# A change to a kernel

A Trainium2 kernel in raw Bass for eight cores. Each change is traced through the code before it is run; then its result is given, and at the end why.

## The inputs

From the reference program:

~~~python
kernel_name = 'mk_prb_d1_jaxref_1024_7b6613'
~~~

The reference program's inputs, by name, type and shape, before any split over the cores:

~~~text
L0_attn_x: float32 [16, 2048, 1024]
L0_attn_wq: float32 [1024, 1024]
L0_attn_wk: float32 [1024, 1024]
L0_attn_wv: float32 [1024, 1024]
L0_attn_wo: float32 [1024, 1024]
L0_attn_pope_bias: float32 [16, 64]
L0_ffn_cn_w1: float32 [1024, 1024]
L0_ffn_cn_b1: float32 [1024]
L0_ffn_cn_w2: float32 [1024, 512]
L0_ffn_cn_b2: float32 [512]
L0_ffn_cn_w3: float32 [512, 256]
L0_ffn_cn_b3: float32 [256]
L0_ffn_cn_w4: float32 [256, 1]
L0_ffn_cn_b4: float32 [1]
L0_ffn_gc_w1: float32 [1024, 512]
L0_ffn_gc_b1: float32 [512]
L0_ffn_gc_w2: float32 [512, 256]
L0_ffn_gc_b2: float32 [256]
L0_ffn_gc_w3: float32 [256, 1]
L0_ffn_gc_b3: float32 [1]
L0_ffn_adaptive_range: float32 [1]
~~~

## The kernel

This version passes the check below. Parts that the changes do not touch are left out, as marked.

~~~python
import numpy as np
import ml_dtypes
import concourse.bass as bass
import concourse.mybir as mybir
from concourse.bass_utils import run_bass_kernel_spmd
F32 = mybir.dt.float32
BF16 = mybir.dt.bfloat16
AF = mybir.ActivationFunctionType
ALU = mybir.AluOpType
AX = mybir.AxisListType
PI = float(np.pi)
S, BATCH, DM, NH = 2048, 2, 1024, 16
D = DM // NH
CK = DM // 128
NP = NH // 2
TB = S // 128
SQC = 1024
QT = 512
NCH = S // QT
C_B1, C_B2, C_B3, C_GB1, C_GB2, C_B4, C_GB3, C_AR, C_POPE, N_SM = 0, 8, 12, 14, 18, 20, 21, 22, 23, 31
class Order:
    def __init__(self):
        self.stages = []
        self.uses = {}
        self.counts = {}
        self.index = {}
        self.place = {}
        self.w = 0
    def add(self, kind, *key, bank=None):
        self.counts[kind] = self.counts.get(kind, 0) + 1
        self.index[(kind,) + key] = self.counts[kind]
        if bank:
            self.uses[bank] = self.uses.get(bank, 0) + 1
            self.place[(kind,) + key] = (bank, self.uses[bank])
        self.stages.append((kind, key))
    def wbank(self):
        self.w += 1
        return f"w{self.w % 2}"
    def nth(self, kind, *key):
        return self.index[(kind,) + key]
    def at(self, kind, *key):
        return self.place[(kind,) + key]
def order_of_work():
    o = Order()
    def qk_unit(s, j, w, ch):
        got = [("qk", s, j, w, ch, c) for c in range(CK)]
        got.append(("qexp", s, j, w, ch))
        got.append(("ln1p", s, j, w, ch))
        if ch % 2:
            got.append(("rope", s, j, w, ch // 2))
        return got
    def v_unit(s, half, tb):
        return [("v", s, half, tb, c) for c in range(CK)] + [("vev", s, half, tb)]
    def put(st):
        first = st[0] in ("qk", "v") and st[-1] == 0
        o.add(*st, bank=o.wbank() if first else None)
    def pv(s, n, later, now):
        j, i = n // 64, n % 64
        key = (s, j, i // 32, i // 16 % 2, i % 16)
        if i % 16 == 0:
            o.add("pvstart", *key[:4], bank="pv0")
            o.uses["pv1"] = o.uses.get("pv1", 0) + 1
        o.add("pv", *key)
        if i % 16 == 15:
            o.add("evac", *key[:4])
            for r in range(4):
                later.append((now + 2 + 2 * r, ("rcp",) + key[:4] + (r,)))
            later.append((now + 10, ("nmul",) + key[:4]))
    def attention(s):
        later = []
        for j in range(NP):
            fills = []
            if j + 1 < NP:
                for u in range(8):
                    fills += qk_unit(s, j + 1, u // 4, u % 4)
                    if j < 4 and u % 2:
                        fills += v_unit(s, 1, 4 * j + u // 2)
            k = 0
            while k < len(fills):
                if fills[k][0] == "ln1p":
                    tail = [fills.pop(k)]
                    if k < len(fills) and fills[k][0] == "rope":
                        tail.append(fills.pop(k))
                    k = min(k + 2, len(fills))
                    fills[k:k] = tail
                    k += len(tail)
                else:
                    k += 1
            side = {}
            if j == 0:
                side.setdefault(0, []).append(("ld_wv", s, 1))
            if j + 2 < NP:
                side.setdefault(0, []).append(("ld_wqk", s, j + 2))
            if j == 0:
                side.setdefault(0, []).append(("ones1", s))
            if j + 1 < NP:
                for r, i in enumerate((11, 13, 14, 28)):
                    side.setdefault(i, []).append(("ktab", s, j + 1, r))
            if j == 1:
                for c, i in enumerate((12, 15, 29, 31, 45, 47, 60, 62)):
                    side.setdefault(i, []).append(("gcsum", s, c))
            if s == 0 and 2 <= j < 6:
                for b in range(4):
                    tb = 4 * (j - 2) + b
                    side.setdefault(0 + 16 * b, []).append(("ldu", tb, 0))
                    side.setdefault(12 + 16 * b, []).append(("stat", 1, tb))
            if s == 0 and j == 6:
                side.setdefault(10, []).append(("rstd", 1))
            if j == NP - 1:
                side.setdefault(0, []).extend([("ld_w1", s), ("ld_wo", s), ("ld_gw1", s)])
                side.setdefault(40, []).append(("gc1", s))
            mm = [k for k, st in enumerate(fills) if st[0] in ("qk", "v")]
            total, given, pos = len(mm), 0, 0
            for i in range(64):
                n = j * 64 + i
                o.add("score", s, j, i // 32, i // 16 % 2, i % 16)
                ahead = 0
                while i % 16 == 2 and ahead < 4 and given < total and n > 2:
                    if fills[pos][0] in ("qk", "v"):
                        given += 1
                        ahead += 1
                    put(fills[pos])
                    pos += 1
                if n >= 2:
                    pv(s, n - 2, later, n)
                for st in side.get(i, ()):
                    if st[0] == "ldu":
                        o.add(*st, bank=f"u{st[1] % 2}")
                    elif st[0] == "gc1":
                        o.add(*st, bank=o.wbank())
                    else:
                        o.add(*st)
                due = [st for t, st in later if t <= n]
                later[:] = [(t, st) for t, st in later if t > n]
                for st in due:
                    o.add(*st)
                target = min(total, -(-total * (i + 1) // 60))
                while given < target or (pos < len(fills) and fills[pos][0] not in ("qk", "v")):
                    if fills[pos][0] in ("qk", "v"):
                        given += 1
                    put(fills[pos])
                    pos += 1
            while pos < len(fills):
                put(fills[pos])
                pos += 1
        for n in (NP * 64 - 2, NP * 64 - 1):
            pv(s, n, later, NP * 64)
        for _, st in later:
            o.add(*st)
    def lnorm(s, tb):
        o.add("lnorm", s, tb)
        o.add("lntr", s, tb, bank=f"s{tb % 2}")
    for s in range(BATCH):
        o.add("ld_wv", s, 0)
# ... lines 155 to 158 left out
        if s == 0:
            for tb in range(6):
                o.add("ldx0", tb, bank=f"l{tb % 6}")
            o.add("stat", 0, 0)
            o.add("stat", 0, 1)
            lnorm(0, 0)
            units = [(w, ch) for ch in range(NCH) for w in (1, 0)]
            late = []
            for t in range(TB):
                if t + 6 < TB:
                    o.add("ldx0", t + 6, bank=f"l{t % 6}")
                if t == 6:
                    o.add("ld_tabs", s)
                if t + 1 < TB:
                    lnorm(0, t + 1)
                if t == 9:
                    o.add("trig")
                    for r in range(4):
                        o.add("ktab", s, 0, r)
                if t >= 1:
                    for st in v_unit(s, 0, t - 1)[:-1]:
                        put(st)
                if t >= 2:
                    o.add("vev", s, 0, t - 2)
                if t + 2 < TB:
                    o.add("stat", 0, t + 2)
                if t in (10, 11, 12, 13):
                    w, half = t % 2, (t - 10) // 2
                    if half == 0:
                        for ch in range(2):
                            for st in qk_unit(s, 0, w, ch):
                                if st[0] == "rope":
                                    late.append(st)
                                else:
                                    put(st)
                if t in (12, 14):
                    o.add(*late.pop(0))
            for st in v_unit(s, 0, TB - 1)[:-1]:
                put(st)
            o.add("vev", s, 0, TB - 2)
            o.add("vev", s, 0, TB - 1)
            for w in (1, 0):
                for ch in (2, 3):
                    for st in qk_unit(s, 0, w, ch):
                        put(st)
            o.add("ld_wqk", s, 1)
            o.add("ld_small")
        else:
            o.add("ld_tabs", s)
            for r in range(4):
                o.add("ktab", s, 0, r)
            late = []
            for u in range(8):
                for st in qk_unit(s, 0, 1 - u // 4, u % 4):
                    if st[0] == "rope":
                        late.append(st)
                    else:
                        put(st)
                if u >= 2:
                    for st in v_unit(s, 0, u - 2):
                        put(st)
                if u % 2 == 0 and late:
                    o.add(*late.pop())
            for tb in range(6, TB):
                for st in v_unit(s, 0, tb):
                    put(st)
                if tb == 6:
                    o.add(*late.pop())
        attention(s)
        for b in range(2):
            o.add("ldx", s, b, bank=f"x{b}")
        if s == 0:
            o.add("ldu", 0, 1, bank="u0")
        o.add("negw", s)
        def unit(kind, q, ob):
            o.add(kind, s, q, ob, bank=o.wbank())
        due, ready = [], [0, 1]
        def flush(first=True):
            def fin1(tb):
                ready.remove(tb)
                o.add("fin1", s, tb)
                if tb + 2 < TB:
                    o.add("ldx", s, tb + 2, bank=f"x{tb % 2}")
            for tb in list(ready):
                if first and ("f4t", s, tb // 4, 2) in o.index:
                    fin1(tb)
            while due and ("fin1", s, due[0]) in o.index:
                tb = due.pop(0)
                o.add("fin2", s, tb)
                o.add("store", s, tb)
                if tb + 2 < TB:
                    ready.append(tb + 2)
        def fill(pool, n):
            for _ in range(min(n, len(pool))):
                kind, *key = pool.pop(0)
                if kind == "wo":
                    tb, h = key
                    while h == 0 and tb - 2 in due:
                        flush()
                    o.add("wo", s, tb, h, bank=f"s{tb % 2}" if h == 0 else None)
                    if h:
                        due.append(tb)
                else:
                    unit(kind, *key)
        def norm(tb):
            o.add("lnorm", 1, tb)
            if tb + 1 < TB:
                o.add("ldu", tb + 1, 1, bank="u0")
        def norm_out(tb, pool):
            if s:
                return
            if pool and pool[0][0] == "wo" and pool[0][2]:
                fill(pool, 1)
            flush()
            o.add("lntr", 1, tb, bank=f"s{tb % 2}")
        def outs(lo, hi):
            return [("wo", h // 2, h % 2) for h in range(2 * lo, 2 * hi)]
        def vu(kind, q, lo=0, hi=CK):
            return [(kind, q, ob) for ob in range(lo, hi)]
        for ob in range(CK):
            unit("u", 0, ob)
            if ob == 4:
                o.add("gca", s)
        def mixed(a, b):
            got = []
            while a or b:
                got += a[:2] + b[:2]
                a, b = a[2:], b[2:]
            return got
        fills = [vu("vv", 0) + vu("u", 1) + vu("vv", 1, 0, 4),
                 vu("vv", 1, 4) + mixed(outs(0, 4), vu("u", 2)) + vu("vv", 2, 0, 2),
                 vu("vv", 2, 2) + mixed(outs(4, 8), vu("u", 3)),
                 vu("vv", 3) + outs(8, 12) + (outs(12, 14) if s else [])]
        for q in range(NCH):
            pool = fills[q]
            extra = len(pool) - 20
            for it in range(3):
                for ob in range(4):
                    o.add("f2", s, q, it, ob, bank=o.wbank())
                if q == 0 and it == 0:
                    o.add("gc2", s, bank="pv1")
                    o.add("gcb", s)
                fill(pool, 1 if it else 2)
                flush()
                o.add("f3", s, q, it, 0, bank=o.wbank())
                fill(pool, 1 if it else 2)
                flush()
                if s == 0 and it:
                    norm_out(4 * q + 2 * it - 2, pool)
                    flush()
                    norm(4 * q + 2 * it - 1)
                o.add("f3", s, q, it, 1, bank=o.wbank())
                if q == 0 and it == 0:
                    o.add("gc3", s, bank="pv1")
                    o.add("gcc", s)
                fill(pool, 1)
                flush()
                if it < 2:
                    o.add("f4b", s, q, it, bank="pv0")
                o.add("f4t", s, q, it, bank="pv1")
                if it < 2:
                    for g in range(4):
                        fill(pool, 1)
                        o.add("mix", s, q, it + 1, g)
                    flush()
                    fill(pool, 1 + it + max(0, extra - it))
                    flush()
                    if s == 0:
                        if it:
                            norm_out(4 * q + 1, pool)
                        flush()
                        norm(4 * q + 2 * it)
                else:
                    fill(pool, len(pool))
                    norm_out(4 * q + 3, pool)
                    flush(q == 3)
        for tb in range(14 if s else 12, TB):
            fill(outs(tb, tb + 1), 2)
            flush()
    return o
def build_program():
    nc = bass.Bass("TRN2", target_bir_lowering=False)
    def inp(name, shape):
        return nc.dram_tensor(name, shape, F32, kind="ExternalInput").ap()
    x_d = inp("x", [BATCH, S, DM])
    wqk_d = inp("wqk", [NP, 128, 2 * CK * 128])
    wv_d = inp("wv", [2, 128, CK * 512])
    wo_d = inp("wo", [128, CK * DM])
    w1_d, w2_d, w3_d = inp("cnw1", [128, CK * DM]), inp("cnw2", [128, CK * 512]), inp("cnw3", [128, 4 * 256])
    w4_d = inp("cnw4", [128, 2 * 128])
    g1_d, g2_d, g3_d = inp("gcw1", [128, CK * 512]), inp("gcw2", [128, 4 * 256]), inp("gcw3", [128, 2 * 128])
    sm_d = inp("small", [128, N_SM])
    out_d = nc.dram_tensor("out", [BATCH, S, DM], F32, kind="ExternalOutput").ap()
    inv = 10000.0 ** (-(np.arange(D, dtype=np.float64) / D))
    fr = np.arange(S, dtype=np.float64)[None, :] * inv[:, None]
    cs, sn = np.cos(fr), np.sin(fr)
    tc_d = nc.inline_tensor(np.concatenate([cs, cs], 0).astype(ml_dtypes.bfloat16), "cosc").ap()
    ts_d = nc.inline_tensor(np.concatenate([sn, sn], 0).astype(ml_dtypes.bfloat16), "sinc").ap()
    ident_d = nc.inline_tensor(np.eye(128, dtype=ml_dtypes.bfloat16), "identc").ap()
    A = nc.alloc_sbuf_tensor
    sm, ident = A("sm", [128, N_SM], F32), A("ident", [128, 128], BF16)
    w3t, gw2t = A("w3t", [128, 4 * 256], BF16), A("gw2t", [128, 4 * 256], BF16)
    w4r, gw3r = A("w4r", [128, 256], BF16), A("gw3r", [128, 256], BF16)
    epsc = A("epsc", [128, 3], F32)
    ang, negb, cosb, sinb, msinb = [A(n, [128, NP], F32) for n in ("ang", "negb", "cosb", "sinb", "msinb")]
    bst = [A(f"bst{i}", [128, 12], F32) for i in range(2)]
    mv = A("mv", [128, BATCH * TB * 2], F32)
    rs = A("rs", [128, BATCH * TB], F32)
    gcv, hgp, hg1, hg2 = A("gcv", [128, CK], F32), A("hgp", [128, 4], F32), A("hg1", [128, 4], BF16), A("hg2", [128, 2], BF16)
    tgf, cA, cB, gtmp = A("tgf", [128, 1], F32), A("cA", [128, 1], F32), A("cB", [128, 1], F32), A("gtmp", [128, 2], F32)
    cb = [A(f"cb{p}", [128, QT], BF16) for p in range(2)]
    tzt = [A(f"tzt{p}", [128, 4], F32) for p in range(2)]
    ct = [[A(f"ct{p}_{it}", [128, 4], F32) for it in range(3)] for p in range(2)]
    cf = [[A(f"cf{p}_{n}", [128, 4], F32) for n in ("m", "al", "be", "m1", "m2", "s", "br", "nbr", "mr", "k1", "k2")] for p in range(2)]
    regions = {}
    top = 0
    for name, size in (("xn", 32), ("ai", 16), ("v0", 24), ("v1", 24), ("qk", 32), ("tab", 24), ("w", 16), ("pt", 6), ("pvs", 8), ("u", 8), ("ex", 8)):
        regions[name] = top
        top += size * 1024
    base, _ = nc.bump_sbuf(top)
    def R(name, region, at, width, dtype):
        return nc.alloc_sbuf_tensor_at(name, [128, width], dtype, offset=base + regions[region] + at)
    K = 1024
    xn = R("xn", "xn", 0, CK * S, BF16)
    ai = [R(f"ai{j}", "ai" if j < 4 else "v0", (j % 4) * 4 * K, S, BF16) for j in range(NP)]
    V = [R("V0", "v0", 0, TB * 768, BF16), R("V1", "v1", 0, TB * 768, BF16)]
    lx = [R(f"lx{i}", "v1", i * 4 * K, DM, F32) for i in range(6)]
    xt = [R(f"xt{i}", "v1", i * 8 * K, DM, F32) for i in range(2)]
    yt = [R(f"yt{i}", "v1", i * 8 * K + 4 * K, DM, F32) for i in range(2)]
    nw1 = R("nw1", "v1", 16 * K, 4 * DM, BF16)
    qe = [[R(f"qe{p}_{h}", "qk", p * 16 * K + h * 4 * K, S, BF16) for h in range(2)] for p in range(2)]
    ke = [[R(f"ke{p}_{h}", "qk", p * 16 * K + 8 * K + h * 4 * K, S, BF16) for h in range(2)] for p in range(2)]
    gw1 = R("gw1", "qk", 0, CK * 512, F32)
    h1 = [R("h1A", "v0", 16 * K, CK * QT, BF16), R("h1B", "qk", 0, CK * QT, BF16)]
    h2, h3 = R("h2", "qk", 8 * K, 4 * QT, BF16), R("h3", "qk", 12 * K, 2 * QT, BF16)
    tz = R("tz", "qk", 14 * K, QT, F32)
    ut_ = [R("ua", "qk", 16 * K, CK * QT, BF16), R("ub", "pvs", 0, CK * QT, BF16)]
    vt_ = [R("va", "qk", 24 * K, CK * QT, BF16), R("vb", "ex", 0, CK * QT, BF16)]
    mx = [R("mx0", "pt", 4 * K, 2 * QT, BF16), R("mx1", "u", 4 * K, 2 * QT, BF16)]
    alb = R("alb", "u", 6 * K, QT, BF16)
    Tc, Ts = R("Tc", "tab", 0, S, BF16), R("Ts", "tab", 4 * K, S, BF16)
    TcK, TsK = R("TcK", "tab", 8 * K, S, BF16), R("TsK", "tab", 12 * K, S, BF16)
    mag = [R(f"mag{i}", "tab", (16 + 2 * i) * K, 1024, BF16) for i in range(2)]
    etmp = R("etmp", "tab", 20 * K, 1024, F32)
    woT = R("woT", "tab", 0, CK * DM, BF16)
    w2t = R("w2t", "tab", 16 * K, CK * 512, BF16)
    wqk = [R(f"wqk{i}", "w", i * 4 * K, 2 * CK * 128, BF16) for i in range(2)]
    wvt = R("wvt", "w", 8 * K, CK * 512, BF16)
    w1t = R("w1t", "w", 0, CK * DM, BF16)
    pt = [R(f"pt{i}", "pt", i * 2 * K, SQC, BF16) for i in range(3)]
    xnb = [R(f"xnb{i}", "pt", i * 2 * K, DM, BF16) for i in range(2)]
    stg, rec = R("stg", "pvs", 0, SQC, F32), R("rec", "pvs", 4 * K, SQC, F32)
    ut = [R(f"ut{i}", "u", i * 4 * K, DM, F32) for i in range(2)]
    ps_s = [nc.alloc_psum_tensor(f"ps_s{i}", [128, 1024], F32) for i in range(2)]
    ps_pv = [nc.alloc_psum_tensor(f"ps_pv{i}", [128, 512], F32) for i in range(2)]
    ps_w = [nc.alloc_psum_tensor(f"ps_w{i}", [128, 512], F32) for i in range(2)]
    o = order_of_work()
    nth, at = o.nth, o.at
    LAST = TB * 4 * NP
# ... lines 418 to 424 left out
    sem = {n: nc.alloc_semaphore(n) for n in names}
    def pw(bank):
        return ps_w[int(bank[1])]
    def pe_program(pe):
        def free(bank, n):
            if n > 1:
                pe.wait_ge(sem[f"{bank}_free"], n - 1)
        pe.wait_ge(sem["ident_ld"], 16)
        for kind, key in o.stages:
            if kind == "lntr":
                s, tb = key
                bank, n = at(kind, *key)
                pe.wait_ge(sem["lnorm_done"], nth("lnorm", s, tb))
                free(bank, n)
                dst = ps_s[tb % 2].bitcast(BF16)
# ... lines 440 to 442 left out
            elif kind == "v":
                s, half, tb, c = key
                bank, n = at("v", s, half, tb, 0)
                if c == 0:
                    if tb == 0:
                        pe.wait_ge(sem["wv_ld"], 16 * nth("ld_wv", s, half))
                    if half == 0:
                        b, k = at("lntr", s, tb)
                        pe.wait_ge(sem[f"{b}_free"], k)
                    free(bank, n)
# ... lines 453 to 456 left out
            elif kind == "qk":
                s, j, w, ch, c = key
                bank, n = at("qk", s, j, w, ch, 0)
                if c == 0:
                    pe.wait_ge(sem[f"wqk_ld{j % 2}"], 16 * (s * 4 + j // 2 + 1))
                    if j == 0:
                        for tb in (4 * ch + 2, 4 * ch + 3):
                            b, k = at("lntr", s, tb)
                            pe.wait_ge(sem[f"{b}_free"], k)
                    free(bank, n)
# ... lines 467 to 470 left out
            elif kind == "score":
                s, j, hh, sq, blk = key
                n = nth("score", *key)
                if hh == 0 and sq == 0 and blk == 0:
                    pe.wait_ge(sem["rope_done"], max(nth("rope", s, j, w, 1) for w in range(2)))
                    if j == 0:
                        for b in range(2):
# ... lines 478 to 485 left out
            elif kind == "pv":
                s, j, hh, sq, blk = key
                n = nth("pv", *key)
                pe.wait_ge(sem["exp_done"], n)
                if blk == 0 and hh == 0 and sq == 0 and j % 4 == 0:
                    pe.wait_ge(sem["ones_done"], 2 * s + 1 + j // 4)
                if hh == 0 and sq == 0 and j in (0, 4):
                    b, k = v_bank[(s, j // 4, blk)]
                    pe.wait_ge(sem[f"{b}_free"], k)
                _, use = at("pvstart", s, j, hh, sq)
                at_v = blk * 768 + j % 4 * 192 + hh * 64
                for m in range(2):
                    if blk == 0:
                        free(f"pv{m}", use if m == 0 else use + pv1_off[s])
                    mm = pe.matmul(ps_pv[m][:], V[j // 4][:, at_v:at_v + 128], pt[(n - 1) % 3][:, m * 512:(m + 1) * 512],
                                   start=(blk == 0), stop=(blk == TB - 1))
                    if blk == TB - 1 and m == 0:
                        mm.then_inc(sem["pv0_full"], 1)
                if blk == TB - 1:
# ... lines 505 to 529 left out
            elif kind == "gc3":
# ... lines 531 to 535 left out
                mm.then_inc(sem["pv1_full"], 1)
            elif kind in ("u", "vv"):
                s, q, ob = key
                bank, n = at(kind, *key)
                if q == 0 and ob == 0:
                    pe.wait_ge(sem["w1_ld"], 16 * (s + 1)) if kind == "u" else pe.wait_ge(sem["negw_done"], s + 1)
                free(bank, n)
                for k in range(CK):
                    t = k if kind == "u" else (k + 4) % CK
                    if kind == "vv" and 2 <= t < 6:
                        lhs = nw1[:, (t - 2) * DM + ob * 128:(t - 2) * DM + (ob + 1) * 128]
                    else:
# ... lines 548 to 550 left out
            elif kind == "f2":
                s, q, it, ob = key
                bank, n = at(kind, *key)
                if ob == 0 and q == 0 and it == 0:
                    pe.wait_ge(sem["w2_ld"], 16 * (s + 1))
                free(bank, n)
                for k in range(CK):
                    if ob == 0 and it and k in (0, 4, 6):
                        pe.wait_ge(sem["mixg_done"], 2 * nth("mix", s, q, it, max(1, k // 2)))
                    if ob == 0 and it == 0 and k in (0, CK - 1):
                        for kk in ((CK - 3, CK - 2) if k == 0 else (k,)):
                            hb, hn = at("u", s, q, kk)
# ... lines 563 to 578 left out
            elif kind in ("f4b", "f4t"):
# ... lines 580 to 593 left out
                mm.then_inc(sem[f"{bank}_full"], 1)
            elif kind == "wo":
                s, tb, h = key
                bank, n = at("wo", s, tb, 0)
                if h == 0:
                    if tb == 0:
# ... lines 600 to 608 left out
    for kind, key in o.stages:
        if (kind,) + key in o.place:
            b, n = at(kind, *key)
            gone[b] = n
            if kind == "v":
                v_bank[key[:3]] = (b, n)
        if kind == "score" and key[1:] == (0, 0, 0, 0):
            s_used[(kind,) + key] = (gone["s0"], gone["s1"])
        if kind == "pvstart" and key[1:] == (0, 0, 0):
            pv1_off[key[0]] = gone.get("pv1", 0) + 1 - gone["pv0"]
    def act_program(act):
# ... lines 620 to 625 left out
        for kind, key in o.stages:
            if kind == "stat" and key[0] == 0 or kind == "rstd":
                if kind == "stat":
                    s, tb = key
                    lo, hi, need = tb, tb + 1, nth("stat", s, tb)
                else:
                    lo, hi, need = TB, 2 * TB, nth("stat", 1, TB - 1)
                act.wait_ge(sem["mv_done"], need)
                act.activation(rs[:, lo:hi], mv[:, 2 * lo + 1:2 * hi:2], AF.Ln, bias=epsc[:, 0:1], scale=1.0).then_inc(sem["rln_done"], 1)
                n_rln += 1
                act.wait_ge(sem["rln_done"], n_rln)
                act.activation(rs[:, lo:hi], rs[:, lo:hi], AF.Exp, bias=0.0, scale=-0.5).then_inc(sem["rs_done"], 1)
            elif kind == "lntr":
                s, tb = key
                bank, n = at(kind, *key)
# ... lines 641 to 689 left out
            elif kind == "u":
# ... lines 691 to 694 left out
                act.copy(ut_[q % 2][:, ob * QT:(ob + 1) * QT], pw(bank)[:]).then_inc(sem[f"{bank}_free"], 1)
            elif kind == "vv":
                s, q, ob = key
                bank, n = at(kind, *key)
# ... lines 699 to 722 left out
            elif kind == "f4t":
# ... lines 724 to 728 left out
                act.activation(tzt[q % 2][:], ps_pv[1][:, 0:4], AF.Tanh, bias=gtmp2[:], scale=0.5).then_inc(sem["pv1_free"], 1)
            elif kind == "fin1":
                s, tb = key
                q, b, i = tb // 4, tb % 4, tb % 2
                n = nth(kind, *key)
                sc, k1, k2 = [cf[q % 2][k][:, b:b + 1] for k in (5, 9, 10)]
                act.wait_ge(sem["coef_done"], s * NCH + q + 1)
                act.wait_ge(sem[f"x{i}_ld"], 16 * at("ldx", s, tb)[1])
                if at("ldx", s, tb)[1] > 1:
                    act.wait_ge(sem[f"out{i}_st"], 16 * (at("ldx", s, tb)[1] - 1))
                act.activation(yt[i][:, 0:256], xt[i][:, 0:256], AF.Identity, bias=k1, scale=sc)
                act.activation(yt[i][:, 256:768], xt[i][:, 256:768], AF.Identity, bias=k2, scale=sc)
# ... lines 741 to 743 left out
    for kind, key in o.stages:
        if kind == "pvstart":
            pv1_uses.append(at(kind, *key)[1] + pv1_off[key[0]])
    mix_steps = {}
    for kind, key in o.stages:
        if kind == "mix":
            mix_steps[key] = nth(kind, *key)
    def prev_chunk(s, q):
        return (s, q - 1) if q else (s - 1, NCH - 1)
    def dve_program(v):
        v.memset(epsc[:, 0:1], 1e-5)
# ... lines 755 to 757 left out
        v.wait_ge(sem["small_ld"], 16)
        v.tensor_scalar(ang[:], sm[:, C_POPE:C_POPE + NP], 0.0, -2 * PI, ALU.min, ALU.max).then_inc(sem["ang_done"], 1)
        v.wait_ge(sem["ang_done"], 2)
        v.tensor_scalar(gtmp[:, 0:1], sm[:, C_GB3:C_GB3 + 1], 0.5, None, ALU.mult)
# ... lines 762 to 764 left out
        for kind, key in o.stages:
# ... lines 766 to 771 left out
            elif kind == "ktab":
# ... lines 773 to 776 left out
                if r == 0:
                    if j == 0:
                        v.wait_ge(sem["tabs_ld"], 32 * (s + 1))
                    else:
                        v.wait_ge(sem["rope_done"], max(nth("rope", s, j - 1, w, 1) for w in range(2)))
                    v.tensor_scalar(TcK[:], Ts[:], msinb[:, j:j + 1], None, ALU.mult).then_inc(sem["ktab_done"], 1)
                elif r == 1:
# ... lines 784 to 790 left out
            elif kind == "stat":
                s, tb = key
                n = nth(kind, *key)
                src = ut[tb % 2] if s else lx[tb % 6]
                b, k = at("ldu", tb, 0) if s else at("ldx0", tb)
                v.wait_ge(sem[f"{b}_ld"], 16 * k)
                if n > 2:
# ... lines 798 to 801 left out
                v.bn_aggr(mv[:, 2 * (s * TB + tb):2 * (s * TB + tb) + 2], bst[n % 2][:]).then_inc(sem["mv_done"], 1)
            elif kind == "lnorm":
                s, tb = key
                n = nth(kind, *key)
# ... lines 806 to 809 left out
                if s:
                    b, c = at("ldu", tb, 1)
                    v.wait_ge(sem[f"{b}_ld"], 16 * c)
                if n > 2:
                    ps, ptb = divmod(n - 3, TB)
                    b, c = at("lntr", ps, ptb)
                    v.wait_ge(sem[f"{b}_full"], c)
                v.tensor_scalar(xnb[tb % 2][:], src[:], mv[:, 2 * k:2 * k + 1], rs[:, k:k + 1], ALU.subtract, ALU.mult).then_inc(sem["lnorm_done"], 1)
# ... lines 818 to 823 left out
            elif kind == "rope":
# ... lines 825 to 830 left out
                dst = (ke if w else qe)[j % 2]
                c0 = half * 1024
                for hh in range(2):
                    lo = hh * 64
                    v.tensor_mul(dst[hh][0:64, c0:c0 + 1024], mag[n % 2][lo:lo + 64, :], cs_[lo:lo + 64, c0:c0 + 1024])
                    op = v.tensor_mul(dst[hh][64:128, c0:c0 + 1024], mag[n % 2][lo:lo + 64, :], sn_[lo:lo + 64, c0:c0 + 1024])
                op.then_inc(sem["rope_done"], 1)
            elif kind == "evac":
# ... lines 839 to 847 left out
            elif kind == "rcp":
                s, j, hh, sq, r = key
                _, use = at("pvstart", s, j, hh, sq)
                v.wait_ge(sem["pv0_free"], use) if r < 2 else v.wait_ge(sem["pv1_free"], use + pv1_off[s])
                lo, hi = hh * 64, 64 - hh * 64
                v.reciprocal(rec[lo:lo + 64, r * 256:(r + 1) * 256], stg[hi:hi + 64, r * 256:(r + 1) * 256]).then_inc(sem["rcp_done"], 1)
            elif kind == "nmul":
                s, j, hh, sq = key
                n = nth(kind, *key)
                lo = hh * 64
                for m in range(2):
                    v.wait_ge(sem["rcp_done"], 4 * n - 2 + 2 * m)
                    v.tensor_mul(ai[j][lo:lo + 64, sq * SQC + m * 512:sq * SQC + (m + 1) * 512], stg[lo:lo + 64, m * 512:(m + 1) * 512],
                                 rec[lo:lo + 64, m * 512:(m + 1) * 512]).then_inc(sem["nmul_done"], 1)
            elif kind == "gcsum":
                s, c = key
                for tb in (TB - 2, TB - 1):
                    b, k = at("lntr", s, tb)
                    v.wait_ge(sem[f"{b}_free"], k)
                v.reduce_sum(gcv[:, c:c + 1], xn[:, c * S:(c + 1) * S], axis=AX.X).then_inc(sem["gcsum_done"], 1)
# ... lines 868 to 897 left out
            elif kind == "f4t":
# ... lines 899 to 903 left out
                if it == 2:
                    m, al, be, m1, m2, sc, br, nbr, mr, k1, k2 = cf[q % 2]
                    c1, c2, c3 = ct[q % 2]
                    b0 = s * TB + 4 * q
                    rq, mq = rs[:, b0:b0 + 4], mv[:, 2 * b0:2 * b0 + 8:2]
                    if s * NCH + q >= 2:
                        v.wait_ge(sem["twist_done"], 4 * (s * NCH + q - 1))
                    v.wait_ge(sem["ct_done"], k)
                    def step(op):
                        op.then_inc(sem["coef_step"], 1)
                    e = 11 * (s * NCH + q)
                    step(v.tensor_mul(m[:], c1[:], c2[:]))
                    step(v.tensor_add(be[:], c1[:], c2[:]))
                    step(v.tensor_mul(mr[:], mq, rq))
                    v.wait_ge(sem["coef_step"], e + 2)
                    step(v.tensor_scalar(al[:], m[:], -1.0, 1.0, ALU.mult, ALU.add))
                    step(v.tensor_mul(m1[:], c3[:], be[:]))
                    v.wait_ge(sem["coef_step"], e + 4)
                    step(v.tensor_mul(m2[:], c3[:], al[:]))
                    v.wait_ge(sem["coef_step"], e + 6)
                    step(v.tensor_sub(al[:], al[:], m1[:]))
                    step(v.tensor_add(be[:], be[:], m2[:]))
                    v.wait_ge(sem["coef_step"], e + 8)
# ... lines 927 to 940 left out
            elif kind == "mix":
# ... lines 942 to 951 left out
                if it == 1:
                    for ob in (2 * g, 2 * g + 1):
                        b, k = at("vv", s, q, ob)
                        v.wait_ge(sem[f"{b}_free"], k)
                    c_ = cb[0][:].unsqueeze(1).broadcast_to([128, 2, QT])
                    m2 = mx[g % 2][:].rearrange("p (a t) -> p a t", a=2)
                    if nth("mix", s, q, 1, 0) > 1 or g >= 2:
                        k = nth("mix", s, q, 1, g - 2) if g >= 2 else nth("mix", *prev_chunk(s, q), 1, g + 2)
                        v.wait_ge(sem["mixg_done"], 2 * k)
# ... lines 961 to 963 left out
                else:
# ... lines 965 to 971 left out
                    v.tensor_add(u2, u2, v2).then_inc(sem["mix_done"], 1)
            elif kind == "fin1":
                s, tb = key
                q, b, i = tb // 4, tb % 4, tb % 2
# ... lines 976 to 982 left out
            elif kind == "fin2":
                s, tb = key
                i = tb % 2
                bank, k = at("wo", s, tb, 0)
                v.wait_ge(sem["twist_done"], nth("fin1", s, tb))
                v.wait_ge(sem[f"{bank}_full"], k)
                v.tensor_add(yt[i][:], ps_s[tb % 2][:], yt[i][:]).then_inc(sem[f"{bank}_free"], 1)
    def pool_program(pool):
        for kind, key in o.stages:
            if kind == "ld_wv":
# ... lines 993 to 996 left out
                elif s:
                    b, n = at("vv", s - 1, NCH - 1, CK - 1)
                    pool.wait_ge(sem[f"{b}_full"], n)
                pool.dma_start(wvt[:], wv_d[half]).then_inc(sem["wv_ld"], 16)
            elif kind == "ld_wqk":
# ... lines 1002 to 1006 left out
                elif s:
                    b, n = at("vv", s - 1, NCH - 1, CK - 1)
                    pool.wait_ge(sem[f"{b}_full"], n)
                pool.dma_start(wqk[j % 2][:], wqk_d[j]).then_inc(sem[f"wqk_ld{j % 2}"], 16)
            elif kind == "vones":
                (s,) = key
                if s:
                    b, n = at("wo", s - 1, TB - 1, 0)
                    pool.wait_ge(sem[f"{b}_full"], n)
                pool.memset(V[0][:].rearrange("p (b x d) -> p b x d", x=3, d=64)[:, :, 1, :], 1.0).then_inc(sem["ones_done"], 1)
# ... lines 1017 to 1021 left out
            elif kind == "ones1":
# ... lines 1023 to 1025 left out
                else:
                    for i in range(2):
                        pool.wait_ge(sem[f"out{i}_st"], 16 * at("ldx", s - 1, TB - 2 + i)[1])
                pool.memset(V[1][:].rearrange("p (b x d) -> p b x d", x=3, d=64)[:, :, 1, :], 1.0).then_inc(sem["ones_done"], 1)
            elif kind == "ld_w1":
# ... lines 1031 to 1039 left out
    def sp_program(sp):
        for kind, key in o.stages:
# ... lines 1042 to 1050 left out
            elif kind == "ld_tabs":
                (s,) = key
                if s:
                    b, n = at("wo", s - 1, TB - 1, 0)
                    sp.wait_ge(sem[f"{b}_full"], n)
                sp.dma_start(Tc[:], tc_d).then_inc(sem["tabs_ld"], 16)
                sp.dma_start(Ts[:], ts_d).then_inc(sem["tabs_ld"], 16)
            elif kind == "ldu":
                tb, again = key
                b, n = at(kind, *key)
                if again:
                    if tb:
                        sp.wait_ge(sem["lnorm_done"], nth("lnorm", 1, tb - 1))
                    else:
                        sp.wait_ge(sem["mv_done"], nth("stat", 1, TB - 1))
# ... lines 1066 to 1068 left out
            elif kind == "ld_gw1":
                (s,) = key
                sp.wait_ge(sem["score_full"], nth("score", s, NP - 2, 1, 1, TB - 1))
                sp.dma_start(gw1[:], g1_d).then_inc(sem["gw1_ld"], 16)
            elif kind == "ldx":
                s, tb = key
                b, n = at(kind, *key)
                if tb < 2:
                    sp.wait_ge(sem["pv1_full"], pv1_uses[4 * NP * (s + 1) - 1])
                else:
                    sp.wait_ge(sem["twist_done"], nth("fin1", s, tb - 2))
                sp.dma_start(xt[tb % 2][:], x_d[s, tb * 128:(tb + 1) * 128, :]).then_inc(sem[f"{b}_ld"], 16)
            elif kind == "store":
                s, tb = key
                b, n = at("wo", s, tb, 0)
                sp.wait_ge(sem[f"{b}_free"], n)
                sp.dma_start(out_d[s, tb * 128:(tb + 1) * 128, :], yt[tb % 2][:]).then_inc(sem[f"out{tb % 2}_st"], 16)
        for i in range(2):
            sp.wait_ge(sem[f"out{i}_st"], 16 * o.uses[f"x{i}"])
    with nc.Block() as block:
# ... lines 1089 to 1092 left out
        block.sync(sp_program)
    return nc
_NC_CACHE = {}
def _get_nc(S, BATCH):
    key = (S, BATCH)
    if key not in _NC_CACHE:
        _NC_CACHE[key] = build_program()
    return _NC_CACHE[key]
def kernel(L0_attn_x, L0_attn_wq, L0_attn_wk, L0_attn_wv, L0_attn_wo, L0_attn_pope_bias,
           L0_ffn_cn_w1, L0_ffn_cn_b1, L0_ffn_cn_w2, L0_ffn_cn_b2, L0_ffn_cn_w3, L0_ffn_cn_b3,
# ... lines 1103 to 1109 left out
    def f32(a):
        return np.ascontiguousarray(np.asarray(a, np.float32))
    def rows(w):
        w = f32(w)
        return f32(w.reshape(w.shape[0] // 128, 128, w.shape[1]).transpose(1, 0, 2).reshape(128, -1))
    def cols(b):
        return f32(b).reshape(-1, 128).T
    wq, wk, wv, wo = f32(L0_attn_wq), f32(L0_attn_wk), f32(L0_attn_wv), f32(L0_attn_wo)
    pairs = [w.reshape(8, 128, 8, 128).transpose(0, 3, 2, 1) for w in (wq, wk)]
    wqk = f32(np.stack(pairs, 2).reshape(8, 128, 2048))
    wvT = f32(wv.reshape(2, 512, 8, 128).transpose(0, 3, 2, 1).reshape(2, 128, 4096))
    woT = f32(wo.reshape(1024, 8, 128).transpose(2, 1, 0).reshape(128, 8192))
    w4 = f32(L0_ffn_cn_w4).reshape(2, 128).T
    g3 = f32(L0_ffn_gc_w3).reshape(2, 128).T
# ... lines 1124 to 1128 left out
    shared = {
        "wqk": wqk, "wv": wvT, "wo": woT,
        "cnw1": rows(L0_ffn_cn_w1), "cnw2": rows(L0_ffn_cn_w2), "cnw3": rows(L0_ffn_cn_w3),
        "cnw4": f32(np.repeat(w4[:, :, None], 128, 2).reshape(128, 256)),
# ... lines 1133 to 1137 left out
    for c in range(n_cores):
        im = dict(shared)
        im["x"] = np.ascontiguousarray(x[c * bpc:(c + 1) * bpc])
        in_maps.append(im)
    res = run_bass_kernel_spmd(nc, in_maps, core_ids=list(range(n_cores)))
    return np.concatenate([r["out"] for r in res.results], axis=0)
~~~

## The check

Each version is built for the chip and then run in the instruction-level simulator with its race detector on. The run must end, and the outputs must be finite and agree with the reference within bounds. A version can fail by a data race, a semaphore race, a deadlock, NaN or inf, wrong values, a read of memory that it has not written, or a refusal by the build. The simulator fills memory that was never written with NaN and refuses most reads of bytes that still belong to an earlier tile.

## Change 1, to the kernel above

~~~diff
--- before.py
+++ after.py
@@ -234,23 +234,20 @@
             o.add(kind, s, q, ob, bank=o.wbank())
         due, ready = [], [0, 1]
         def flush(first=True):
-            def fin1(tb):
-                ready.remove(tb)
-                o.add("fin1", s, tb)
-                if tb + 2 < TB:
-                    o.add("ldx", s, tb + 2, bank=f"x{tb % 2}")
             for tb in list(ready):
                 if first and ("f4t", s, tb // 4, 2) in o.index:
-                    fin1(tb)
+                    ready.remove(tb)
+                    o.add("fin1", s, tb)
+                    if tb + 2 < TB:
+                        o.add("ldx", s, tb + 2, bank=f"x{tb % 2}")
             while due and ("fin1", s, due[0]) in o.index:
                 tb = due.pop(0)
                 o.add("fin2", s, tb)
                 o.add("store", s, tb)
-                if tb + 2 < TB:
-                    ready.append(tb + 2)
-        def fill(pool, n):
-            for _ in range(min(n, len(pool))):
-                kind, *key = pool.pop(0)
+                if 1 <= tb < TB - 1:
+                    ready.append(tb + 1)
+        def fill(units):
+            for kind, *key in units:
                 if kind == "wo":
                     tb, h = key
                     while h == 0 and tb - 2 in due:
@@ -261,79 +258,75 @@
                 else:
                     unit(kind, *key)
         def norm(tb):
-            o.add("lnorm", 1, tb)
-            if tb + 1 < TB:
-                o.add("ldu", tb + 1, 1, bank="u0")
-        def norm_out(tb, pool):
-            if s:
-                return
-            if pool and pool[0][0] == "wo" and pool[0][2]:
-                fill(pool, 1)
-            flush()
-            o.add("lntr", 1, tb, bank=f"s{tb % 2}")
-        def outs(lo, hi):
-            return [("wo", h // 2, h % 2) for h in range(2 * lo, 2 * hi)]
+            if s == 0:
+                o.add("lnorm", 1, tb)
+                if tb + 1 < TB:
+                    o.add("ldu", tb + 1, 1, bank="u0")
+        def norm_out(tb):
+            if s == 0:
+                o.add("lntr", 1, tb, bank=f"s{tb % 2}")
+        def wo(tb):
+            return [("wo", tb, 0), ("wo", tb, 1)]
         def vu(kind, q, lo=0, hi=CK):
             return [(kind, q, ob) for ob in range(lo, hi)]
         for ob in range(CK):
             unit("u", 0, ob)
             if ob == 4:
                 o.add("gca", s)
-        def mixed(a, b):
-            got = []
-            while a or b:
-                got += a[:2] + b[:2]
-                a, b = a[2:], b[2:]
-            return got
-        fills = [vu("vv", 0) + vu("u", 1) + vu("vv", 1, 0, 4),
-                 vu("vv", 1, 4) + mixed(outs(0, 4), vu("u", 2)) + vu("vv", 2, 0, 2),
-                 vu("vv", 2, 2) + mixed(outs(4, 8), vu("u", 3)),
-                 vu("vv", 3) + outs(8, 12) + (outs(12, 14) if s else [])]
         for q in range(NCH):
-            pool = fills[q]
-            extra = len(pool) - 20
+            pool = [vu("vv", 0) + vu("u", 1) + vu("vv", 1, 0, 4), vu("vv", 1, 4) + vu("u", 2) + vu("vv", 2, 0, 2),
+                    vu("vv", 2, 2) + vu("u", 3), vu("vv", 3)][q]
+            def take(n):
+                got, pool[:] = pool[:n], pool[n:]
+                return got
+            b = 4 * q - 4
+            a0, b0, c0, m0 = take(2), take(2), take(1), take(4)
+            if q == 0:
+                e0, a1, b1, c1, m1, e1, a2, b2 = take(2), take(1), take(1), take(1), take(4), take(2), [], []
+            elif q < 3:
+                e0, a1, b1, c1, m1, e1, a2, b2 = wo(b), wo(b + 1)[:1], wo(b + 1)[1:], take(1), take(4), wo(b + 2), wo(b + 3)[:1], wo(b + 3)[1:]
+            elif s:
+                e0, a1, b1, c1, m1, e1, a2, b2 = wo(b), wo(b + 1)[:1], wo(b + 1)[1:], [], wo(b + 2) + wo(b + 3), wo(b + 4), wo(b + 5)[:1], wo(b + 5)[1:]
+            else:
+                e0, a1, b1, c1, m1, e1, a2, b2 = wo(b), wo(b + 1)[:1], wo(b + 1)[1:], [], wo(b + 2), [], wo(b + 3)[:1], wo(b + 3)[1:]
+            phases = ((a0, b0, c0, m0, e0), (a1, b1, c1, m1, e1), (a2, b2, take(len(pool)), [], []))
             for it in range(3):
+                fa, fb, fc, fm, fe = phases[it]
                 for ob in range(4):
                     o.add("f2", s, q, it, ob, bank=o.wbank())
                 if q == 0 and it == 0:
                     o.add("gc2", s, bank="pv1")
                     o.add("gcb", s)
-                fill(pool, 1 if it else 2)
+                fill(fa)
                 flush()
                 o.add("f3", s, q, it, 0, bank=o.wbank())
-                fill(pool, 1 if it else 2)
-                flush()
-                if s == 0 and it:
-                    norm_out(4 * q + 2 * it - 2, pool)
-                    flush()
+                fill(fb)
+                if it:
+                    norm_out(4 * q + 2 * it - 2)
                     norm(4 * q + 2 * it - 1)
                 o.add("f3", s, q, it, 1, bank=o.wbank())
                 if q == 0 and it == 0:
                     o.add("gc3", s, bank="pv1")
                     o.add("gcc", s)
-                fill(pool, 1)
+                fill(fc)
                 flush()
                 if it < 2:
                     o.add("f4b", s, q, it, bank="pv0")
                 o.add("f4t", s, q, it, bank="pv1")
                 if it < 2:
                     for g in range(4):
-                        fill(pool, 1)
+                        fill(fm[g:g + 1])
                         o.add("mix", s, q, it + 1, g)
+                    fill(fe)
+                    if it:
+                        norm_out(4 * q + 1)
                     flush()
-                    fill(pool, 1 + it + max(0, extra - it))
-                    flush()
-                    if s == 0:
-                        if it:
-                            norm_out(4 * q + 1, pool)
-                        flush()
-                        norm(4 * q + 2 * it)
+                    norm(4 * q + 2 * it)
                 else:
-                    fill(pool, len(pool))
-                    norm_out(4 * q + 3, pool)
+                    norm_out(4 * q + 3)
                     flush(q == 3)
         for tb in range(14 if s else 12, TB):
-            fill(outs(tb, tb + 1), 2)
+            fill(wo(tb))
             flush()
     return o
 def build_program():
~~~

### Trace

1. The diff, hunk by hunk.
   - `flush`: inlines `fin1`. After `fin2(tb)` it now appends `tb + 1` for `1 <= tb < TB - 1`, in place of `tb + 2`. This touches stages `fin1`, `fin2`, `store` and `ldx`, and so `twist_done`, `out0_st`, `out1_st`, banks x0/x1 and buffers `xt`, `yt`.
   - `fill`: takes a list of units in place of a pool and a count.
   - `norm`, `norm_out`: guard on `s == 0`; `norm_out` loses its `flush()` and its half-`wo` completion. Banks s0/s1 are touched.
   - `fills`, `mixed`, `outs` are replaced by `pool`, `take`, `wo(tb)` and explicit phases a, b, c, m, e. Banks w0/w1 and s0/s1 are touched.
   - Tail loop: `fill(wo(tb))`, then one `flush()`.

2. Unit supply. Is every `u`, `vv` and `wo` still emitted once?
   - q=0: the pool has 8+8+4=20 units and the takes are 2+2+1+4+2+1+1+1+4+2=20. `vv` of q=0 ends at `fm[2]`, and mix g=3, which waits for `vv` 6 and 7, follows it.
   - q=1: 4+8+2=14, taken as 9+1+4. q=2: 6+8=14, the same.
   - q=3: 8, taken as 2+2+1+3. `vv` 7 is `fm[2]`, before mix g=3.
   - `wo` tiles for s=0: q=1 gives 0–3, q=2 gives 4–7, q=3 gives 8–11, the tail 12–15. For s=1, q=3 gives 8–13 and the tail 14–15. The supply is complete.

3. Does the lost `flush()` in `norm_out` leave PE waiting at `lntr` for a `fin2` that comes later in the order? Take s=0, q=1.
   - The first flush of it=0 adds `fin1(0)` and `fin1(1)`. `e0` = wo 0, and its flush adds `fin2(0)`.
   - it=1: wo 1 in two halves, then `lntr(1,4)` on s0, whose previous use is wo 0, already with a `fin2`. The flush after `fc` adds `fin2(1)` and puts 2 in `ready`. `fe` = wo 2; `lntr(1,5)` on s1 follows `fin2(1)`. The flush adds `fin1(2)`, `fin2(2)`, and `ready` is [3].
   - it=2: `fin1(3)`, wo 3, `lntr(1,6)` on s0 after `fin2(2)`, then `fin2(3)`, then `lntr(1,7)` on s1.
   Each `lntr` finds its bank's previous `fin2` already ordered, and no `lntr` falls between two halves of one `wo` in the same bank. q=2 repeats this with 4–7.

4. s=0, q=3 differs: wo 10 is in `m1` and `e1` is empty. `lntr(1,13)` is on s1, whose last user is wo 9; `fin2(9)` comes at the flush after `fc`. The flush after `lntr(1,13)` adds `fin1(10)`, `fin2(10)`, so `lntr(1,14)` on s0 is covered. `fin2(11)` precedes `lntr(1,15)`. This path closes.

5. The s=0 tail. After `fin2(11)`, `ready` is [12], and `flush(q == 3)` adds `fin1(12)` because `f4t` of q=3, it=2 now exists. wo 12 with its flush gives `fin2(12)` and `ready` [13]. wo 13 gives `fin1(13)`, `fin2(13)`. wo 14 gives 14, wo 15 gives 15. Each flush retires one tile and there are as many flushes as tiles, so `due` ends empty and all 16 stores are emitted.

6. Coefficient reuse: `f4t` at it=2 waits for `twist_done >= 4 * (s * NCH + q - 1)`. For q=2 that is 4, so `fin1(0..3)`, present from q=1. For q=3 it is 8, and `fin1(7)` comes in q=2, it=2. For s=1, q=0 it is 12, below the 16 of s=0. These waits point backwards.

7. s=1, q=3. Can `while h == 0 and tb - 2 in due: flush()` spin, and does `due` drain?
   - it=0: `fin1(8)`, wo 8, `fin2(8)`, `ready` [9]. it=1: `fin1(9)`, wo 9, `fin2(9)`, `ready` [10].
   - `m1`: wo 10 and wo 11; `due` is [10, 11].
   - `e1`: wo 12 finds 10 in `due`, so a flush adds `fin1(10)`, `fin2(10)`, `ready` [11], and the while loop stops. `due` becomes [11, 12]. The next flush adds `fin1(11)`, `fin2(11)`, `ready` [12].
   - it=2: wo 13; 11 is gone. `due` is [12, 13]. `fin1(12)` is held back because `("f4t", 1, 3, 2)` is not in the index yet.
   - After that `f4t`: `flush(True)` adds `fin1(12)`, `fin2(12)`, `ready` [13]. The for loop over `ready` has finished, so 13 stays. `due` is [13].
   There is no endless loop at build, but one finished `wo` is left queued.

8. The s=1 tail, `range(14, 16)`.
   - tb=14: 12 is not in `due`, so no extra flush. `due` is [13, 14]. The flush adds `fin1(13)` with `ldx(1,15)`, then `fin2(13)`, `ready` [14]. `due` is [14].
   - tb=15: 13 is not in `due`. `due` is [14, 15]. The flush adds `fin1(14)`, `fin2(14)`, and since 14 < 15, `ready` [15]. The while test finds no `fin1` for 15 and stops.
   The loop ends there. No later flush exists, so `fin1(1,15)`, `fin2(1,15)` and `store(1,15)` are never emitted. Under the old `tb + 2` rule two tiles could be ready together and a single flush could retire both.

9. Who waits for that store? SP ends with `sp.wait_ge(sem[f"out{i}_st"], 16 * o.uses[f"x{i}"])`. `ldx` is emitted for tiles 0 and 1 and at every `fin1` with `tb + 2 < TB`. `fin1` 0–13 all exist in both batches, so tile 15's `ldx` exists and `uses["x1"]` is 8+8=16, a target of 256. The stores on odd tiles number 8 for s=0 and 7 for s=1: 15 × 16 = 240. The Trainium skill has a DMA's completion counted by an increment of 16, so no partial count makes up the gap. For i=0 there are 16 stores, 256, and that wait is met. The i=1 wait stays at 240 of 256 for ever.

10. Does something fail earlier? The table lookups printed for s=1's last tile need `wo`, `ldx` and `fin1` of tile 13, which exist; for s=1, the `s - 1` lookups and `prev_chunk` at q=0 refer to batch 0, which is complete, and `prev_chunk` at q > 0 refers to batch 1's own previous chunk. The left-out lines of the ACT, Pool and SP programs are not judged. In the printed waits traced above, references point to earlier stages.

11. Weighing. The s=0 schedule and the bank reuse close. The missing last tile of batch 1 is certain on every schedule: its output rows are not stored, and before any comparison the SP queue's last wait cannot be met. The forecast is a hang, with `out1_st` at 240 of 256.

Verdict before the run: it deadlocks (chance of passing: 3 in 100).

### Result

The version deadlocked.

~~~text
DeadlockException: Deadlock detected!
simulate(): machine quiescent with 5 timeline(s) still parked — deadlock:
  Core 0: SP is stuck at I-20585 (EventSemaphore, just after kernel.py:1078): out1_st (Sem122) is 240 and must be >= 256. Everything found on this core that adds to it has run; SP I-20581 (DMACopy, kernel.py:1078) is the last in program order.
  Core 0: DVE is stuck at I-20596 (EventSemaphore, just after kernel.py:982): barrier_Pool_Activation_PE_DVE_SP_release (Sem97) is 0 and must be >= 1. PL I-20601 (EventSemaphore) would add 4, but comes 1 instruction after I-20600, where PL is stuck.
  Core 0: PE is stuck at I-20594 (EventSemaphore, just after kernel.py:597): barrier_Pool_Activation_PE_DVE_SP_release (Sem97) is 0 and must be >= 1. PL I-20601 (EventSemaphore) would add 4, but comes 1 instruction after I-20600, where PL is stuck.
  Core 0: ACT is stuck at I-20592 (EventSemaphore, just after kernel.py:734): barrier_Pool_Activation_PE_DVE_SP_release (Sem97) is 0 and must be >= 1. PL I-20601 (EventSemaphore) would add 4, but comes 1 instruction after I-20600, where PL is stuck.
  Core 0: PL is stuck at I-20600 (EventSemaphore, just after kernel.py:1032): barrier_Pool_Activation_PE_DVE_SP_gather (Sem96) is 3 and must be >= 4. SP I-20597 (Drain) would add 1, but comes 2 instructions after I-20585, where SP is stuck.
~~~

## Trying a fix

Steps 8 and 9 found this fault: the last printed `flush()` leaves batch 1's tile 15 queued, so SP sees `out1_st` at 240 of 256; the four barrier waits follow from it. The repair supplies one more `flush()` after the tail loop.

~~~diff
--- before.py
+++ after.py
@@ -329,4 +329,5 @@
             fill(wo(tb))
             flush()
+        flush()
     return o
 def build_program():
~~~

For batch 1 the added call finds `ready` [15] and `due` [15], and emits `fin1`, `fin2` and `store`; `out1_st` reaches 256. The `fin1` wait for 240 refers to stores already ordered, and `ldx(1,15)` exists. For batch 0 both lists are empty, so nothing is added. The `tb + 1` rule and the new phases stay. The remaining risk is a race or a wrong value in the new schedule that the hang hid. Chance of passing: 90 in 100.

The patched version passed the check.

The run confirms that one more `flush()` after the tail loop emits tile 15's missing stages and that the new schedule then passes the whole check; the patched version was not run on a chip. The patch cures the fault and adds no wait beyond those of the missing stages. Nothing is given up: the `tb + 1` rule and the explicit phases stay. In batch 0 the added call finds both lists empty.

## Why change 1 failed

The rule comes from the code: SP's final wait counts the uses of x0 and x1, so every `ldx` needs a matching `store`. `ldx` of tile tb + 2 is added with `fin1(tb)`, while `store` needs its own tile's `fin1` and `fin2`.

Before the change `ready.append(tb + 2)` let two tiles be ready together. With `tb + 1`, a tile from 2 on becomes ready only after the `fin2` of the tile before it, so in batch 1's tail each `flush()` finishes one tile. Tiles 13, 14 and 15 were left for the two `flush()` calls of the tail loop. A chip would be harmed too: by the Trainium skill's page on debugging hangs, an unsatisfiable semaphore wait hangs (not run).

The trace in hindsight. The forecast of a hang was right. Step 8 decided it, from the backlog counted in step 7, and step 9's arithmetic is the printed pair of values. Steps 3 to 6 hold. Step 10 left the unprinted lines unjudged; the failing run reached SP's final wait and the closing barrier on the other four queues, and the patched version passed, so no second fault was hidden behind the hang in this check.

To carry over. When a host-side scheduling loop with ready and due lists changes how many items one call can release, run both lists by hand to the end of every batch and check that they are empty. Then compare the number of stores emitted with the count the final wait expects.
